# A change to a kernel

A Trainium2 kernel in raw Bass. Each change is traced through the code before it is run; then its result is given, and at the end why.

## The inputs

The reference program's inputs, by name, type and shape:

~~~text
L0_attn_hidden_states: float32 [4, 1024, 128]
L0_attn_W_in: float32 [512, 128]
L0_attn_W_out: float32 [128, 256]
L0_attn_conv_w_fwd: float32 [256, 4]
L0_attn_conv_b_fwd: float32 [256]
L0_attn_Wx_fwd: float32 [96, 256]
L0_attn_Wdt_fwd: float32 [256, 64]
L0_attn_bdt_fwd: float32 [256]
L0_attn_A_log_fwd: float32 [256, 16]
L0_attn_D_fwd: float32 [256]
L0_attn_conv_w_rev: float32 [256, 4]
L0_attn_conv_b_rev: float32 [256]
L0_attn_Wx_rev: float32 [96, 256]
L0_attn_Wdt_rev: float32 [256, 64]
L0_attn_bdt_rev: float32 [256]
L0_attn_A_log_rev: float32 [256, 16]
L0_attn_D_rev: float32 [256]
L0_ffn_weight: float32 [128, 128]
L0_ffn_ln_gamma: float32 [128]
L0_ffn_ln_beta: float32 [128]
~~~

## The kernel

This version passes the check below. Parts that the changes do not touch are left out, as marked.

~~~python
import concourse.bass as bass
from concourse import mybir
from contextlib import ExitStack
BATCH, SEQ, MODEL = 4, 1024, 128
INNER, STATES, TAPS, RANK = 256, 16, 4, 64
P = 128
DT = INNER // P
CHUNK = 512
CHUNKS = SEQ // CHUNK
TT = CHUNK // P
TILES = BATCH * SEQ // P
FWD, REV = 0, 1
GROUPS = ((FWD, 0), (FWD, 1), (REV, 1), (REV, 0))
NG = len(GROUPS)
RING = 4
QUAD, BLOCK = 4, 32
UNITS = STATES // QUAD * INNER // BLOCK // 2
TRANSPOSE_REV, COPY_REV = (4, 5), (5, 6)
# ... lines 19 to 24 left out
CLOSING = {"save": 3, "start sum": 3, "gate": 2, "output": 4, "residual": 5, "mean": 6, "deviation": 6,
           "scale": 8, "keep": 9, "transpose": 10, "affine": 13, "largest": 15}
EXPS_AFTER = ((2, 4, 6, 8, 10, 14, 14, 16, 18, 24, 24, 24, 26, 28, 30, 32),
              (2, 4, 6, 8, 10, 14, 14, 16, 18, 24, 24, 24, 26, 28, 30, 32),
              (2, 4, 6, 8, 10, 14, 15, 16, 18, 20, 22, 25, 26, 28, 30, 32),
              (2, 4, 6, 8, 10, 12, 14, 16, 18, 24, 24, 25, 26, 28, 30, 32))
B_AHEAD = 3
DA_BANKS = 3
STATE_QUADS = (((0, 1, 2, 3), (0, 3, 1, 2)),) * NG
TOKEN_QUADS = ((3,),) * NG
B_QUADS = STATES // QUAD - 1
DA_SLOTS = 4
# ... lines 37 to 44 stand in the diff
          (0, 1, 4, 5, 8, 9, 12, 14))
NPC = sum(len(units) for units in POOL_C)
NVC = NG * UNITS - NPC
LN1_EPS, LN2_EPS, QUANT_EPS, QB = 1e-5, 1e-3, 1e-5, 128.0
ROUND = 1.5 * 2.0 ** 23
EXP, SILU, SOFTPLUS = "exp_and_others", "silu_and_others", "softplus"
def half_of(n):
    return n // (UNITS // DT)
def place_of(n):
    return n % (UNITS // DT) // 2
def quad_of(s, n):
    return STATE_QUADS[s][half_of(n)][place_of(n)]
def by_token(s, n):
    return quad_of(s, n) in TOKEN_QUADS[s]
TOKEN_UNITS = tuple(tuple(n for n in range(UNITS) if by_token(s, n)) for s in range(NG))
TOKEN_HALVES = tuple((s, n, e) for s in range(NG) for n in TOKEN_UNITS[s] for e in range(2))
POOL_UNITS = tuple((s, n) for s in range(NG) for n in range(UNITS) if not by_token(s, n))
def token_half(b, s, n, e):
    return len(TOKEN_HALVES) * b + TOKEN_HALVES.index((s, n, e))
def scan_of_token_half(j):
    b, at = divmod(j, len(TOKEN_HALVES))
    s, n, e = TOKEN_HALVES[at]
    return 2 * (UNITS * (NG * b + s) + n) + e
def turned(b, s, k):
    return token_half(b, s, max(n for n in TOKEN_UNITS[s] if quad_of(s, n) == k), 1) + 1
def products(b, s, k, f=2):
    with_quad = [i for i in range(NG) if k in TOKEN_QUADS[i]]
    return 2 * QUAD * (2 * (len(with_quad) * b + sum(i < s for i in with_quad)) + (f if s in with_quad else 0))
# ... lines 73 to 78 left out
def scan_of_pool_unit(j):
    b, at = divmod(j, len(POOL_UNITS))
    s, n = POOL_UNITS[at]
    return 2 * (UNITS * (NG * b + s) + n)
def slot_of(n):
    return 2 * half_of(n) + n % 2
def column_block(n, e):
    return slice(BLOCK * (2 * (n % 2) + e), BLOCK * (2 * (n % 2) + e + 1))
# ... lines 87 to 100 left out
def build(nc, h, w_in, w_out, conv_w_f, conv_b_f, wx_f, wdt_f, bdt_f, alog_f, d_f,
# ... lines 102 to 109 left out
    with ExitStack() as ctx:
# ... lines 111 to 117 left out
        stack = sb("stack", [P, BLOCK])
        select = sb("select", [P, STATES // QUAD, P])
# ... lines 120 to 130 left out
        state_of = sb("state_of", [P, QUAD])
        neg_a = sb("neg_a", [P, DT, QUAD, 2, STATES // QUAD])
# ... lines 133 to 147 left out
        dt_rep, dtx_rep = step_rep[:, :, :, 0, :], step_rep[:, :, :, 1, :]
        bc_rep = sb("bc_rep", [P, 2, B_QUADS, 2, CHUNK])
        b_rep, c_rep = bc_rep[:, :, :, 0, :], bc_rep[:, :, :, 1, :]
# ... lines 151 to 155 left out
        b_cols = sb("b_cols", [P, 2, TT, QUAD])
        dbx_tok = {3: sb("dbx_tok", [P, TT, INNER, QUAD])[:, :, :, :]}
        da_sb = sb("da_sb", [P, DA_SLOTS, CHUNK])
# ... lines 159 to 170 left out
        half = sb("half", [P, TILES])
# ... lines 172 to 177 left out
        a_rows = xn[:, 0:2, :].rearrange("p t m -> p (t m)").rearrange("p (k i) -> p k i", i=QUAD)
        xn_t = step_rep[:, 0:DT].rearrange("p r e c t -> p (r e c t)")
        xhat_row = xhat[:, :, :].rearrange("p t m -> p (t m)")
        x1_last = bc_rep[:, 0].rearrange("p k c t -> p (k c t)").rearrange("p (j m) -> p j m", m=P)
# ... lines 182 to 184 left out
        mv_last = ch[:, 0, 1, 0:TILES * 2].rearrange("p (j s) -> p j s", s=2)
        rstd_last = ch[:, 1, 0, 0:TILES]
        bias_last = ch[:, 1, 1, 0:TILES]
        w_q_scaled = ch[:, 2, 0, 0:P]
        x1_rows = nc.dram_tensor("x1_rows", (P, TILES, P), f32).ap()
        xn_rows = nc.dram_tensor("xn_rows", (P, (BATCH - 1) * SEQ), f32).ap()
        bc_rows = nc.dram_tensor("bc_rows", (NG, STATES, 2, CHUNK), f32).ap()
        y_ps = pb("y_ps", [P, DT, CHUNK])
        da_ps = pb("da_ps", [P, DA_BANKS, CHUNK])
        c_ps = pb("c_ps", [P, 2, CHUNK])
        pre = pb("pre", [P, CHUNK])
        (w_in_in, conv_in, w_raw_in, weights_in, dt_cols_in, cols_in, ident_zero, ident_ready, pads_ready, raw_zero, half_ready, small_dve, select_ready, weights_ps,
         weights_sb, a_ps, a_log_ready, a_exp, a_ready, diag_ready, h_in_ready, h_res_ready, ht_ps, ht_sb, z_ps,
         z_raw, silu_z_ready, scaled_ready, w_conv_ps, w_conv_sb, conv_ps, conv_sb, xs_ready, x_dbl_ps, x_dbl_sb,
         u_ps, u_taken, dt_ready, dtx_ready, first_dtx, conv_b_in, h_first_in,
         rows_stored, dbx_ready, da_ready, scanned, carried, c_ps_ready, ch_vector,
         ch_pool, summed, y_saved, g_ready, o_ps, resid_ready, stats_ready, mv_ready,
         spread_ready, rstd_ready, bias_ready, x1_ready, x1_stored, x1_in, xn_ready, xn_ps, xn_sb, max_ready, all_max, ones_ready, limits_ready, clipped_pool,
         w_sum, w_sum_all, wq_ready, wq_scaled, bias_last_ready, clipped, out_ps, mv_last_ready,
         rstd_last_ready, final_ready, stored, g_half, last_spread, last_rstd, x1_sum, final_dve,
         dtx_t_ps, dbx_ps, xn_stored, xn_in) = [sem(n) for n in (
             "w_in_in conv_in w_raw_in weights_in dt_cols_in cols_in ident_zero ident_ready pads_ready raw_zero half_ready small_dve select_ready weights_ps "
             "weights_sb a_ps a_log_ready a_exp a_ready diag_ready h_in_ready h_res_ready ht_ps ht_sb z_ps "
             "z_raw silu_z_ready scaled_ready w_conv_ps w_conv_sb conv_ps conv_sb xs_ready x_dbl_ps x_dbl_sb "
             "u_ps u_taken dt_ready dtx_ready first_dtx conv_b_in h_first_in "
             "rows_stored dbx_ready da_ready scanned carried c_ps_ready ch_vector "
             "ch_pool summed y_saved g_ready o_ps resid_ready stats_ready mv_ready "
             "spread_ready rstd_ready bias_ready x1_ready x1_stored x1_in xn_ready xn_ps xn_sb max_ready all_max ones_ready limits_ready clipped_pool "
             "w_sum w_sum_all wq_ready wq_scaled bias_last_ready clipped out_ps mv_last_ready "
             "rstd_last_ready final_ready stored g_half last_spread last_rstd x1_sum final_dve "
             "dtx_t_ps dbx_ps xn_stored xn_in").split()]
        bc_in = [[sem(f"bc_in{half}_{k}") for k in range(B_QUADS)] for half in range(2)]
        tokens_scaled = {k: sem(f"tokens_scaled{k}") for k in (3,)}
        b_cols_in = [sem(f"b_cols_in{half}") for half in range(2)]
        step_in = [sem(f"step_in{r}") for r in range(2 * DT)]
        block = ctx.enter_context(nc.Block())
        def following(b, s):
            return (b, s + 1) if s + 1 < NG else (b + 1, 0)
        def before(b, s):
# ... lines 224 to 242 left out
        def chunk_of(s):
            c = GROUPS[s][1]
            return slice(c * CHUNK, (c + 1) * CHUNK)
        def in_scan_order(ap, s):
            return ap if GROUPS[s][0] == FWD else ap[:, ::-1]
        def last_bank(j):
            return (c_ps[:, 0, :], c_ps[:, 1, :], y_ps[:, 0, :], y_ps[:, 1, :],
                    da_ps[:, 0, :], da_ps[:, 1, :], da_ps[:, 2, :], pre[:])[j]
        LAST_ORDER = (0, 1, 2, 3, 4, 5, 7, 6)
        VECTOR_CLIPS, POOL_CLIPS = (0, 1), ((2, 3, 4, 5), (7, 6))
        ones, one_each = h_t[:, 0:P], w_raw[:]
        gamma, inverse, scale_out, scale, limit, minus_limit = (tiny[:, k:k + 1] for k in range(5, 11))
# ... lines 255 to 261 stand in the diff
            return CHUNK - 1 if GROUPS[s][0] == FWD else 0
        @block.sync
        def _(sp):
            directions = ((conv_w_f, conv_b_f, wx_f, wdt_f, bdt_f, alog_f, d_f),
                          (conv_w_r, conv_b_r, wx_r, wdt_r, bdt_r, alog_r, d_r))
            def per_channel(tile, source):
                return sp.dma_start(tile, source.rearrange("(a p) -> p a", p=P), allow_slow_non_contiguous=True)
            def load_step_weights(g):
                wx, wdt = directions[g][2:4]
                sp.dma_start(wx_raw[0:32, g, :], wx[RANK:RANK + 32, :]).then_inc(weights_in, 16)
                sp.dma_start(wx_raw[32:64, g, :], wx[RANK:RANK + 32, :]).then_inc(weights_in, 16)
                sp.dma_start(wx_raw[64:128, g, :], wx[0:RANK, :]).then_inc(weights_in, 16)
# ... lines 274 to 277 left out
            sp.dma_start(h_in[:, 0:TT, :], h_tiles[0][:, 0:TT, :]).then_inc(h_first_in, 16)
            sp.dma_start(h_in[:, TT:2 * TT, :], h_tiles[0][:, TT:2 * TT, :]).then_inc(h_in_ready, 16)
            per_channel(conv_b[:, FWD], conv_b_f).then_inc(conv_b_in, 16)
# ... lines 281 to 296 left out
            def store_rows(b, s):
                sp.wait_ge(x_dbl_sb, NG * b + s + 1)
                sp.dma_start(bc_rows[s].rearrange("n c t -> c n t"), x_dbl[0:2 * STATES, s % 2, :]).then_inc(rows_stored, 16)
            def load_step(b, s, r):
                group = NG * b + s
                if group == 0 and r < 2:
                    sp.wait_ge(first_dtx, 1)
                else:
                    sp.wait_ge(dtx_ready, group + 1)
                if group:
                    sp.wait_ge(da_ready, 2 * (UNITS * (group - 1) + last_of_slot(r) + 1))
                    sp.wait_ge(dbx_ready, pool_b(*before(b, s), last_of_slot(r) + 1))
                for e in range(2):
                    k = BLOCK * (2 * (r % 2) + e)
                    rows = step[k:k + BLOCK, r // 2].rearrange("p c t -> p (c t)")
                    sp.dma_start(step_rep[:, r, e].rearrange("p c t -> p (c t)"),
                                 rows.unsqueeze(1).to_broadcast([BLOCK, QUAD, 2 * CHUNK])).then_inc(step_in[r], 16)
            def load_bc(b, s, k):
                group = NG * b + s
                sp.wait_ge(rows_stored, 16 * (group + 1))
                if group >= 2:
                    sp.wait_ge(dbx_ready, pool_b(*before(b, s)))
                    sp.wait_ge(ch_pool, pool_c(*before(b, s)))
                rows = bc_rows[s, QUAD * k:QUAD * (k + 1)].rearrange("n c t -> n (c t)")
                sp.dma_start(bc_rep[:, s % 2, k].rearrange("p c t -> p (c t)"),
                             rows.unsqueeze(0).to_broadcast([BLOCK, QUAD, 2 * CHUNK])).then_inc(bc_in[s % 2][k], 16)
            def load_b_cols(b, s):
                group = NG * b + s
                sp.wait_ge(rows_stored, 16 * (group + 1))
                if group >= 2:
                    for k in TOKEN_QUADS[s]:
                        sp.wait_ge(tokens_scaled[k], products(*last_with(*before(*before(b, s)), k), k))
                first = min(TOKEN_QUADS[s])
                rows = bc_rows[s, QUAD * first:, 0, :]
                for t in range(TT):
                    sp.dma_start(b_cols[:, s % 2, t, QUAD * (first - 3):], rows[:, t * P:(t + 1) * P].rearrange("i p -> p i"),
                                 allow_slow_non_contiguous=True).then_inc(b_cols_in[s % 2], 16)
            def xn_columns(e):
                return slice(SEQ * (e // 2) + (1 - e % 2) * CHUNK, SEQ * (e // 2) + (2 - e % 2) * CHUNK)
            def store_xn(e):
# ... lines 337 to 345 left out
            def batch(b, first, last):
                for s in range(NG):
# ... lines 348 to 355 left out
                    if not (last and s == NG - 1):
                        store_rows(*nxt)
                        for k in range(B_QUADS):
                            load_bc(*nxt, k)
                        load_b_cols(*nxt)
# ... lines 361 to 369 left out
                        sp.wait_ge(x1_stored, 16 * (2 * BATCH - 2))
                        sp.dma_start(x1_last[:, 0:TILES - 2 * TT, :], x1_rows[:, 0:TILES - 2 * TT, :]).then_inc(x1_in, 16)
                    if last and s == NG - 1:
                        sp.wait_ge(dbx_ready, pool_b(b, s, UNITS // DT))
                        sp.wait_ge(da_ready, 2 * UNITS * group + UNITS)
                        sp.wait_ge(xn_stored, 16 * (2 * BATCH - 2))
                        sp.dma_start(xn_t[:, 0:(BATCH - 1) * SEQ], xn_rows).then_inc(xn_in, 16)
                    if s == NG - 1:
                        store_x1(b, 0)
                        if not last:
                            store_xn(2 * b)
                    if s == 0 and not first:
                        store_x1(b - 1, 1)
                        store_xn(2 * b - 1)
# ... lines 384 to 393 stand in the diff
            sp.wait_ge(x1_stored, 16 * (2 * BATCH - 1))
            sp.wait_ge(summed, UNITS * (NG * BATCH - 1) + 1)
            sp.dma_start(x1_latest, x1_rows[:, TILES - TT:, :]).then_inc(x1_in, 16)
            for c in range(len(LAST_PIECES)):
                if c == len(LAST_PIECES) - 1:
                    sp.wait_ge(final_dve, 1)
                else:
                    sp.wait_ge(final_ready, c + 1)
                sp.dma_start(out_tiles[:, piece_tiles(c), :], z_last[:, piece_tiles(c), :]).then_inc(stored, 16)
            sp.wait_ge(stored, 16 * len(LAST_PIECES))
        @block.gpsimd
        def _(pool):
# ... lines 406 to 412 left out
            nc.gpsimd.memset(half[:], -0.5).then_inc(half_ready, 1)
            pool.wait_ge(half_ready, 1)
            def times_b(b, s, n):
                group, r, k = NG * b + s, slot_of(n), quad_of(s, n)
                if place_of(n) == 0:
                    pool.wait_ge(step_in[r], 2 * 16 * (group + 1))
                if half_of(n) == 0:
                    pool.wait_ge(bc_in[s % 2][k], 16 * (group // 2 + 1))
                j = pool_b(b, s, n)
                if j >= DBX_RING:
                    pool.wait_ge(scanned, scan_of_pool_unit(j - DBX_RING) + 2)
                nc.gpsimd.tensor_tensor(dbx[:, j % DBX_RING], dtx_rep[:, r],
                                        b_rep[:, s % 2, k, :].unsqueeze(1).to_broadcast([P, 2, CHUNK]),
                                        ALU.mult).then_inc(dbx_ready, 1)
            def times_c(b, s, n):
                group, k = NG * b + s, quad_of(s, n)
                pool.wait_ge(bc_in[s % 2][k], 16 * (group // 2 + 1))
                pool.wait_ge(scanned, 2 * (UNITS * group + n + 1))
                if not (group == 0 and n < RING):
                    pool.wait_ge(summed, UNITS * group + n - RING + 1)
                nc.gpsimd.tensor_tensor(ch[:, n % RING], hs[:, n % RING],
                                        c_rep[:, s % 2, k, :].unsqueeze(1).to_broadcast([P, 2, CHUNK]),
                                        ALU.mult).then_inc(ch_pool, 1)
            def times_step(b, s):
                q = NG * b + s
                pool.wait_ge(dt_ready, q)
                pool.wait_ge(xs_ready, q + 1)
                if q:
                    for r in range(2 * DT):
                        pool.wait_ge(step_in[r], 2 * 16 * q)
                nc.gpsimd.tensor_tensor(dtx, dt, xs[:, s % 2], ALU.mult).then_inc(dtx_ready, 1)
            def both_norms(e):
# ... lines 445 to 453 left out
                nc.gpsimd.tensor_tensor(rstd[:].rearrange("p l t -> p (l t)"), spread_of[:].rearrange("p l t -> p (l t)"),
                                        half[:, 0:2 * TT], ALU.pow).then_inc(rstd_ready, 1)
                pool.wait_ge(rstd_ready, e + 1)
                nc.gpsimd.tensor_tensor(bias[:], rstd[:], neg_mean[:].unsqueeze(1).to_broadcast([P, 2, TT]),
                                        ALU.mult).then_inc(bias_ready, 1)
            def batch(b, first, last):
                for s in range(NG):
                    for n in range(UNITS):
                        if n - 1 in POOL_C[s]:
                            times_c(b, s, n - 1)
                        if n + B_AHEAD < UNITS:
                            if not by_token(s, n + B_AHEAD):
                                times_b(b, s, n + B_AHEAD)
                        elif not (last and s == NG - 1):
# ... lines 468 to 470 left out
                        if s == NG - 1 or (s == 0 and not first):
# ... lines 472 to 476 left out
            pool.wait_ge(u_taken, 2)
            pool.wait_ge(xs_ready, 1)
            nc.gpsimd.tensor_tensor(step[:, 1, 1, :], step[:, 1, 0, :], xs[:, 0, 1, :], ALU.mult).then_inc(dtx_ready, 1)
            for n in range(B_AHEAD):
                times_b(0, 0, n)
            def last_norms():
                pool.wait_ge(last_spread, 1)
                nc.gpsimd.tensor_tensor(rstd[:, 1, :], spread_of[:, 1, :], half[:, 0:TT], ALU.pow).then_inc(last_rstd, 1)
# ... lines 485 to 487 left out
                nc.gpsimd.tensor_tensor(rstd[:, 0, :], spread_of[:, 0, :], half[:, 0:TT], ALU.pow).then_inc(rstd_ready, 1)
# ... lines 489 to 497 left out
            for c in range(len(LAST_PIECES)):
# ... lines 499 to 503 left out
                nc.gpsimd.tensor_tensor(rstd_last[:, t], mv_last[:, t, 1], half[:, t],
                                        ALU.pow).then_inc(rstd_last_ready, 1)
        @block.scalar
        def _(act):
            nc.scalar.preload_act_table_set(SILU)
            def copy_ht(b, c):
                act.wait_ge(ht_ps, CHUNKS * b + c + 1)
                bank = c_ps[:, c, :] if isinstance(b, int) and b == 0 else pre[:]
                nc.scalar.copy(h_t[:, PAD + c * CHUNK:PAD + (c + 1) * CHUNK], bank).then_inc(ht_sb, 1)
            def copy_w_conv(g, half):
                act.wait_ge(w_conv_ps, 2 * g + half + 1)
                bank = y_ps[:, half, :] if g == FWD else pre[:]
                nc.scalar.copy(w_conv[:, g, 2 * half:2 * half + 2, :].rearrange("p k e -> p (k e)"), bank).then_inc(w_conv_sb, 1)
            def copy_z(b, j):
                a, c = divmod(j, CHUNKS)
# ... lines 519 to 522 left out
            def prepare(b, s, stage):
                q = NG * b + s
                g, c = GROUPS[s]
                par = s % 2
                zero = isinstance(q, int) and q == 0
                if stage in ("take conv0", "take conv1"):
                    a = int(stage[-1])
                    act.wait_ge(conv_ps, DT * q + a + 1)
                    if a == 0 and not (isinstance(q, int) and q < 2):
                        act.wait_ge(summed, UNITS * (q - 2) + 1)
                        act.wait_ge(dtx_ready, q - 1)
                    bank = c_ps[:, 0, :] if zero and a else pre[:]
                    nc.scalar.activation(xs[:, par, a, :], bank, ACT.Identity, bias=conv_b[:, g, a:a + 1]).then_inc(conv_sb, 1)
# ... lines 536 to 540 left out
                if stage == "copy x_dbl":
                    act.wait_ge(x_dbl_ps, q + 1)
                    if q >= 2:
                        act.wait_ge(u_ps, 2 * (q - 1))
                        act.wait_ge(rows_stored, 16 * (q - 1))
                        act.wait_ge(c_ps_ready, c_banks(*divmod(q - 1, NG)))
                    nc.scalar.copy(x_dbl[:, par, :], pre[:]).then_inc(x_dbl_sb, 1)
                if stage in ("take u0", "take u1"):
                    a = int(stage[-1])
                    act.wait_ge(u_ps, 2 * q + a + 1)
                    if q >= 2 and a == 0:
                        act.wait_ge(dt_ready, q - 1)
                    nc.scalar.activation(u[:, a], pre[:], ACT.Identity, bias=bdt[:, g, a:a + 1]).then_inc(u_taken, 1)
                if stage == "softplus":
                    act.wait_ge(u_taken, 2 * (q + 1))
                    if q:
                        for k in range(2 * DT):
                            act.wait_ge(step_in[k], 2 * 16 * q)
                        act.wait_ge(dtx_ready, q)
                        act.wait_ge(dtx_t_ps, 2 * q)
                    nc.scalar.preload_act_table_set(SOFTPLUS)
                    nc.scalar.activation(dt, u[:], ACT.Softplus).then_inc(dt_ready, 1)
                    nc.scalar.preload_act_table_set(EXP)
            def scale_tokens(b, s, f, n, order):
                group = NG * b + s
                quads, slots = order
                work = [(k, t, i) for k in quads if k in TOKEN_QUADS[s] for t in range(2) for i in range(QUAD)]
                at = slots.index(n)
                for m in range(len(work) * at // len(slots), len(work) * (at + 1) // len(slots)):
# ... lines 570 to 577 left out
                    nc.scalar.activation(dbx_tok[k][:, 2 * f + t, :, i], c_ps[:, 1, t * INNER:(t + 1) * INNER], ACT.Identity,
                                         scale=b_cols[:, s % 2, 2 * f + t, QUAD * (k - 3) + i:QUAD * (k - 3) + i + 1]
# ... lines 580 to 584 left out
            def keep_state(b, s, n):
                act.wait_ge(scanned, DT * (UNITS * (NG * b + s) + n + 2))
                nc.scalar.copy(carry[:, :, n:n + 2].rearrange("p e u -> p u e"),
                               hs[:, n % RING:n % RING + 2, :, last_column(s)]).then_inc(carried, 2)
            def normalise(b_e, h_e):
# ... lines 590 to 595 left out
                for j in range(TT):
                    nc.scalar.activation(xhat[:, j, :], resid[:, j, :], ACT.Identity, scale=rstd[:, 1, j:j + 1],
                                         bias=bias[:, 1, j:j + 1]).then_inc(xn_ready, 1)
            def keep_x1(b_e, h_e):
                e = 2 * b_e + h_e
                if e:
                    act.wait_ge(x1_stored, 16 * e)
                for j in range(TT):
                    nc.scalar.activation(xn[:, j, :], resid[:, j, :], ACT.Identity, scale=rstd[:, 0, j:j + 1],
                                         bias=bias[:, 0, j:j + 1]).then_inc(x1_ready, 1)
            def norm_out(b_e, h_e):
                e = 2 * b_e + h_e
                act.wait_ge(xn_ps, e + 1)
                col = (SEQ * b_e + (1 - h_e) * CHUNK)
                dst = xhat_row
                if b_e == BATCH - 1:
                    act.wait_ge(dbx_ready, pool_b(b_e, NG - 1, UNITS // DT))
# ... lines 613 to 618 stand in the diff
                    g, c = GROUPS[s]
# ... lines 620 to 643 stand in the diff
                            keep_state(b, s - 1, UNITS - 2)
                        if n == CLOSING["save"] and s == 1:
                            act.wait_ge(summed, UNITS * group)
                            nc.scalar.copy(y_fwd[:], y_ps[:]).then_inc(y_saved, 1)
                        if first and s == 0 and n in COPY_REV:
                            copy_w_conv(REV, COPY_REV.index(n))
                        for j in range(DT * CHUNKS):
                            if n == PROJECTIONS_READ[f"z{j}"] and s == j // 2:
                                copy_z(b, j)
                        if s == 2 and not last:
                            for c in range(CHUNKS):
                                if n == PROJECTIONS_READ[f"h{c}"]:
                                    copy_ht(b + 1, c)
                        if s == NG - 1 or (s == 0 and not first):
                            of, h_e = (b, 0) if s else (b - 1, 1)
                            if n == CLOSING["scale"]:
# ... lines 660 to 671 left out
                        for f in range(2):
                            if group == 0 and n in FIRST_TOKENS_SCALED[f][1]:
                                scale_tokens(b, s, f, n, FIRST_TOKENS_SCALED[f])
# ... lines 675 to 680 left out
            act.wait_ge(conv_b_in, 16)
# ... lines 682 to 684 left out
            act.wait_ge(conv_ps, 2)
            act.wait_ge(conv_sb, 1)
            nc.scalar.activation(xs[:, 0, 1, :], c_ps[:, 0, :], ACT.Silu, bias=conv_b[:, FWD, 1:2]).then_inc(xs_ready, 1)
            nc.scalar.preload_act_table_set(SOFTPLUS)
            act.wait_ge(dt_cols_in, 16 * 6)
            prepare(0, 0, "copy x_dbl")
            for a in range(DT):
                act.wait_ge(u_ps, a + 1)
                nc.scalar.activation(step[:, a, 0, :], c_ps[:, 1, :] if a else pre[:], ACT.Softplus,
                                     bias=bdt[:, FWD, a:a + 1]).then_inc(u_taken, 1)
            nc.scalar.preload_act_table_set(EXP)
# ... lines 696 to 704 stand in the diff
            act.wait_ge(dbx_ready, pool_b(BATCH, 0))
            nc.scalar.activation(xn_t[:, SEQ * (BATCH - 1):SEQ * (BATCH - 1) + CHUNK], da_ps[:, 2, :], ACT.Identity,
                                 scale=gamma_col[:], bias=beta_col[:]).then_inc(xn_sb, 1)
            act.wait_ge(bias_ready, 2 * BATCH)
            act.wait_ge(x1_stored, 16 * (2 * BATCH - 1))
            for j in range(TT):
                nc.scalar.activation(xn[:, j, :], pre[:, j * P:(j + 1) * P], ACT.Identity, scale=rstd[:, 0, j:j + 1],
                                     bias=bias[:, 0, j:j + 1]).then_inc(x1_ready, 1)
            for c in range(len(LAST_PIECES) - 1):
                act.wait_ge(bias_last_ready, c + 1)
                for j in LAST_PIECES[c]:
                    for t in range(TT):
                        m = j * TT + t
                        ins = nc.scalar.activation(z_last[:, m, :], last_bank(j)[:, t * P:(t + 1) * P], ACT.Identity,
                                                   scale=rstd_last[:, m:m + 1], bias=bias_last[:, m:m + 1])
                ins.then_inc(final_ready, 1)
        @block.vector
        def _(dve):
# ... lines 723 to 728 left out
            nc.vector.tensor_reduce(stack[:], ident[:].rearrange("p (d i) -> p d i", i=QUAD), X, ALU.add).then_inc(select_ready, 1)
            nc.vector.tensor_copy(select[:].rearrange("p k (d i) -> p k d i", i=QUAD),
                                  ident[:, STATES:2 * STATES].rearrange("p (k i) -> p k i", i=QUAD).unsqueeze(2)
                                  .to_broadcast([P, STATES // QUAD, BLOCK, QUAD])).then_inc(select_ready, 1)
            nc.vector.tensor_copy(spread.rearrange("p j (d i) -> p (j d) i", i=QUAD),
                                  ident[:].unsqueeze(2).to_broadcast([P, P, QUAD])).then_inc(select_ready, 1)
            nc.vector.tensor_reduce(state_of[:], ident[:].rearrange("p (d i) -> p i d", i=QUAD), X, ALU.add)
# ... lines 736 to 757 left out
            def copy_weights():
# ... lines 759 to 762 left out
                nc.vector.tensor_copy(wdt_t[:].rearrange("p g a m -> p (g a m)"), da_ps[:, 2, :]).then_inc(weights_sb, 1)
                dve.wait_ge(u_taken, 1)
                dve.wait_ge(conv_sb, 1)
                nc.vector.tensor_tensor(step[:, 0, 1, :], step[:, 0, 0, :], xs[:, 0, 0, :], ALU.mult).then_inc(first_dtx, 1)
                dve.wait_ge(weights_ps, 3)
                nc.vector.tensor_copy(wx_rev_t[:].rearrange("p a m -> p (a m)"), da_ps[:, 1, 0:DT * P]).then_inc(weights_sb, 1)
                nc.vector.tensor_copy(w_z_t[:], da_ps[:, 1, INNER:2 * INNER]).then_inc(weights_sb, 1)
            def own_states():
                dve.wait_ge(a_ps, 1)
                chained(nc.vector.tensor_tensor(a_rows, da_ps[:, 0, 0:QUAD * 2 * DT * STATES].rearrange("p (k i) -> p k i", i=QUAD),
                                                state_of[:].unsqueeze(1).to_broadcast([P, 2 * DT * STATES, QUAD]), ALU.mult))
                nc.vector.tensor_reduce(neg_a[:].rearrange("p a j g k -> p (a j g k)"), a_rows, X, ALU.add).then_inc(a_log_ready, 1)
            def constants():
                dve.wait_ge(a_exp, 1)
                nc.vector.tensor_scalar(neg_a[:], neg_a[:], -1.0, None, ALU.mult).then_inc(a_ready, 1)
# ... lines 778 to 781 left out
            def times_c(b, s, n):
                group = NG * b + s
                dve.wait_ge(c_ps_ready, c_banks(b, s, n - n % 2) + 1)
                dve.wait_ge(scanned, 2 * (UNITS * group + n + 1))
                if not (group == 0 and n < RING):
                    dve.wait_ge(summed, UNITS * group + n - RING + 1)
                nc.vector.tensor_tensor(ch[:, n % RING], hs[:, n % RING],
                                        c_ps[:, 0, :].unsqueeze(1).to_broadcast([P, 2, CHUNK]),
                                        ALU.mult).then_inc(ch_vector, 1)
            def times_c_pair(b, s, n):
                group = NG * b + s
                dve.wait_ge(c_ps_ready, c_banks(b, s, n - n % 2) + 1)
                dve.wait_ge(scanned, 2 * (UNITS * group + n + 2))
                if not (group == 0 and n < RING):
                    dve.wait_ge(summed, UNITS * group + n - RING + 2)
                nc.vector.tensor_tensor(ch[:, n % RING:n % RING + 2].rearrange("p u e t -> p (u e) t"),
                                        hs[:, n % RING:n % RING + 2].rearrange("p u e t -> p (u e) t"),
                                        c_ps[:, 0, :].unsqueeze(1).to_broadcast([P, 4, CHUNK]),
# ... lines 800 to 840 left out
            def batch(b, first, last):
                for s in range(NG):
                    group = NG * b + s
                    g, c = GROUPS[s]
                    starts = s in (0, 2)
                    for n in range(UNITS):
                        for e in range(2):
                            idx = UNITS * group + n
                            dve.wait_ge(da_ready, 2 * idx + e + 1)
                            factor, term = da_ps[:, (2 * n + e) % DA_BANKS, :], dbx[:, pool_b(b, s, n) % DBX_RING, e, :]
                            if by_token(s, n):
                                j = token_half(b, s, n, e)
                                dve.wait_ge(dbx_ps, j + 1)
                                factor, term = da_sb[:, j % DA_SLOTS, :], factor
                            if e == 0:
                                if not by_token(s, n):
# ... lines 857 to 859 left out
                                elif group:
# ... lines 861 to 863 left out
                                elif n < RING and not starts:
# ... lines 865 to 871 left out
                            nc.vector.tensor_tensor_scan(in_scan_order(hs[:, n % RING, e, :], s),
                                                         in_scan_order(factor, s), in_scan_order(term, s),
                                                         initial, ALU.mult, ALU.add).then_inc(scanned, 1)
                        closing = (b, 0) if s == NG - 1 else (b - 1, 1) if s == 0 and not first else None
# ... lines 876 to 883 left out
                        if not (first and s == 0 and n == 0):
# ... lines 885 to 887 left out
                            elif prev[2] not in POOL_C[prev[1]]:
# ... lines 889 to 891 left out
                        if n == CLOSING["gate"] and s == 0 and not first:
# ... lines 893 to 899 left out
                        if n == CLOSING["largest"] and s == 0 and not first:
# ... lines 901 to 930 left out
            chained(nc.vector.tensor_reduce(gamma, da_ps[:, 2, 0:P], X, ALU.max))
# ... lines 932 to 937 left out
            nc.vector.scalar_tensor_tensor(scale, inverse, QB, scale_out, ALU.mult, ALU.mult).then_inc(small_dve, 1)
# ... lines 939 to 944 left out
            nc.vector.tensor_scalar(w_q_scaled, w_q[:], scale, None, ALU.mult).then_inc(wq_scaled, 1)
            for j in VECTOR_CLIPS[1:]:
                clip(nc.vector, j).then_inc(clipped, 1)
            def last_statistics(c):
                for j in LAST_PIECES[c]:
# ... lines 950 to 952 left out
                done = sum(len(piece) for piece in LAST_PIECES[:c + 1])
# ... lines 954 to 966 left out
            for c in range(len(LAST_PIECES)):
# ... lines 968 to 970 left out
            last_bias(len(LAST_PIECES) - 1)
            dve.wait_ge(bias_last_ready, len(LAST_PIECES))
            for j in LAST_PIECES[-1]:
# ... lines 974 to 979 left out
        def _(pe):
            pe.wait_ge(ident_ready, 1)
            def transpose_scaled(g, half):
                pe.wait_ge(scaled_ready, 2 * g + half + 1)
                bank = y_ps[:, half, :] if g == FWD else pre[:]
                for k in range(2 * half, 2 * half + 2):
                    for a in range(DT):
                        at = ((k % 2) * DT + a) * P
                        ins = nc.tensor.transpose(bank[:, at:at + P], w_scaled[g][:, k, a, :], ident[:])
                ins.then_inc(w_conv_ps, 1)
            def transpose_weights():
# ... lines 991 to 996 left out
                for g in range(2):
                    for a in range(DT):
                        k = DT * g + a
                        ins = nc.tensor.transpose(da_ps[:, 2, k * P:(k + 1) * P], wdt_raw[:, g, a, :], ident[:])
                ins.then_inc(weights_ps, 1)
                for a in range(DT):
                    nc.tensor.transpose(da_ps[:, 1, a * P:(a + 1) * P], wx_raw[:, 1, a * P:(a + 1) * P], ident[:])
                for a in range(DT):
                    ins = nc.tensor.transpose(da_ps[:, 1, (DT + a) * P:(DT + a + 1) * P], w_in_raw[:, DT + a, :], ident[:])
# ... lines 1006 to 1008 left out
            def transpose_h(b, c):
                if c == 0 and isinstance(b, int) and b == 0:
                    pe.wait_ge(h_first_in, 16)
                elif c == 0 or (isinstance(b, int) and b == 0):
                    pe.wait_ge(h_in_ready, 16 * (b + 1))
                if c == 0:
                    if not (isinstance(b, int) and b == 0):
                        pe.wait_ge(z_raw, DT * CHUNKS * b)
                        pe.wait_ge(u_taken, 2 * (NG * b))
                elif not (isinstance(b, int) and b == 0):
                    pe.wait_ge(ht_sb, CHUNKS * b + c)
                bank = c_ps[:, c, :] if isinstance(b, int) and b == 0 else pre[:]
                for t in range(TT):
                    ins = nc.tensor.transpose(bank[:, t * P:(t + 1) * P], h_in[:, c * TT + t, :], ident[:])
                ins.then_inc(ht_ps, 1)
            def project_z(b, j, first=False):
                a, c = divmod(j, CHUNKS)
                if j == 0 and first:
                    pe.wait_ge(w_conv_sb, 4)
                elif j == 0:
                    pe.wait_ge(resid_ready, CHUNKS * b)
                elif j == 2:
                    pe.wait_ge(u_taken, 2 * (NG * b + 3))
# ... lines 1032 to 1035 left out
            def convolve(b, s, a, pre_before, taps=range(TAPS)):
                g, c = GROUPS[s]
                q = NG * b + s
                bank = pre[:]
                if a and not q:
                    bank = c_ps[:, 0, :]
# ... lines 1042 to 1045 left out
                elif taps[0] == 0 and q:
                    pe.wait_ge(conv_sb, DT * q)
                for k in taps:
                    at = c * CHUNK + (k if g == FWD else 2 * PAD - k)
                    ins = nc.tensor.matmul(bank, w_conv[:, g, k, a * P:(a + 1) * P], h_t[:, at:at + CHUNK],
# ... lines 1051 to 1059 left out
            def make_x_dbl(b, s, pre_before=None):
                g, c = GROUPS[s]
# ... lines 1062 to 1067 left out
            def replicate_a():
                pe.wait_ge(dt_cols_in, 16 * 6)
                for a in range(DT):
                    for j in range(QUAD):
                        at = (QUAD * a + j) * 2 * STATES
                        ins = nc.tensor.matmul(da_ps[:, 0, at:at + 2 * STATES], spread[:, j, :], a_log[:, :, a, :], start=True, stop=True)
                ins.then_inc(a_ps, 1)
            def make_u(b, s, a):
                q = NG * b + s
                bank = pre[:]
                if a == 0:
                    pe.wait_ge(x_dbl_sb, q + 1)
                elif isinstance(q, int) and q == 0:
                    bank = c_ps[:, 1, :]
                else:
                    pe.wait_ge(u_taken, 2 * q + 1)
                nc.tensor.matmul(bank, wdt_t[:, GROUPS[s][0], a, :], x_dbl[:, s % 2, :], start=True, stop=True).then_inc(u_ps, 1)
            def broadcast_c(b, s, n):
# ... lines 1086 to 1090 left out
                nc.tensor.matmul(c_ps[:, 0, :], select[:, quad_of(s, n), :], x_dbl[:, s % 2, :],
                                 start=True, stop=True).then_inc(c_ps_ready, 1)
            def add_units(b, s, n):
                wait_c_product(pe, b, s, n)
                wait_c_product(pe, b, s, n + 1)
                for m in (n, n + 1):
                    for e in range(2):
                        ins = nc.tensor.matmul(y_ps[column_block(m, e), half_of(m), :], stack[:], ch[:, m % RING, e, :],
                                               start=False, stop=place_of(m) == STATES // QUAD - 1 and s != 1)
                    ins.then_inc(summed, 1)
            def start_sum(b, s, first):
                g, c = GROUPS[s]
                if s == 0 and first:
                    pe.wait_ge(weights_sb, 2)
                    pe.wait_ge(diag_ready, 4)
                elif s == 0:
                    pe.wait_ge(g_ready, CHUNKS * b)
                elif s == 1:
                    pe.wait_ge(y_saved, b + 1)
                elif s == 3:
# ... lines 1111 to 1115 left out
            def output_product(b, h_e, last):
                e = 2 * b + h_e
                pe.wait_ge(g_ready, e + 1)
                if h_e == 0 and last:
                    pe.wait_ge(u_taken, 2 * NG * BATCH)
                elif h_e == 0:
                    pe.wait_ge(u_taken, 2 * (NG * (b + 1) + 1))
                elif last:
                    pe.wait_ge(xn_sb, e)
                else:
                    pe.wait_ge(u_taken, 2 * (NG * (b + 1) + 2))
# ... lines 1127 to 1132 left out
            def take_tokens(b, s, f):
                group = NG * b + s
                pe.wait_ge(dtx_ready, group + 1)
                if group == 0:
                    pe.wait_ge(first_dtx, 1)
                    pe.wait_ge(u_taken, 2)
# ... lines 1139 to 1147 left out
            def turn_tokens(b, s, n, e):
                group = NG * b + s
                half = 2 * n + e
                pe.wait_ge(tokens_scaled[quad_of(s, n)], products(b, s, quad_of(s, n)))
                pe.wait_ge(scanned, 2 * UNITS * group + half - DA_BANKS + 1)
                at = P * half_of(n) + BLOCK * (2 * (n % 2) + e)
                for t in range(TT):
                    ins = nc.tensor.transpose(da_ps[:, half % DA_BANKS, t * P:(t + 1) * P],
                                              dbx_tok[quad_of(s, n)][:, t, at:at + BLOCK, :].rearrange("p d i -> p (d i)"), ident[:])
                ins.then_inc(dbx_ps, 1)
            def transpose_norm(b, h_e):
# ... lines 1159 to 1162 left out
                elif h_e == 0:
# ... lines 1164 to 1169 left out
            def batch(b, first, last):
                before_conv = ((z_raw, DT * CHUNKS * b + 2), (z_raw, DT * CHUNKS * (b + 1)),
                               (ht_sb, CHUNKS * (b + 2)), (resid_ready, 2 * b + 1))
                before_x_dbl = ((xn_sb, 2 * b) if not first else None, None, None, (xn_sb, 2 * b + 1))
                for s in range(NG):
                    for n in range(UNITS):
# ... lines 1176 to 1187 left out
                        if s == NG - 1 or (s == 0 and not first):
# ... lines 1189 to 1193 left out
                        if first and s == 0 and n in TRANSPOSE_REV:
                            half = TRANSPOSE_REV.index(n)
                            pe.wait_ge(*((w_conv_sb, 2 + half) if half else (u_taken, 2 * 2)))
                            transpose_scaled(REV, half)
                        for j in range(DT * CHUNKS):
                            if n == PROJECTIONS[f"z{j}"] and s == j // 2:
                                project_z(b, j, first)
# ... lines 1201 to 1208 left out
                        if n == CLOSING["start sum"]:
                            start_sum(b, s, first)
                        if n % 2 and n >= 3:
                            add_units(b, s, n - 3)
                        if NG * b + s == 0 and n == FIRST_TOKENS_TAKEN:
# ... lines 1214 to 1218 left out
            def warm_up(times):
                for k in range(times):
                    nc.tensor.transpose(da_ps[:, 0, k % TT * P:(k % TT + 1) * P], ident[:], ident[:])
# ... lines 1222 to 1237 left out
            convolve(0, 1, 0, (u_taken, 2))
# ... lines 1239 to 1252 left out
            def start_last(j):
                if j == LAST_PIECES[-1][0]:
# ... lines 1255 to 1266 left out
            pe.wait_ge(scanned, 2 * UNITS * NG * BATCH)
# ... lines 1268 to 1270 left out
            for t in range(TT):
                ins = nc.tensor.transpose(da_ps[:, 2, t * P:(t + 1) * P], xhat[:, t, :], ident[:])
# ... lines 1273 to 1279 left out
            nc.tensor.matmul(da_ps[:, 2, 0:P], ones, one_each, start=True, stop=True).then_inc(all_max, 1)
            start_last(7)
            pe.wait_ge(wq_scaled, 1)
            for i, j in enumerate(LAST_ORDER):
# ... lines 1284 to 1289 left out
                bank = last_bank(j)
                for t in range(TT):
                    k = (j * TT + t) * P
                    ins = nc.tensor.matmul(bank[:, t * P:(t + 1) * P], xn_t[:, k:k + P], w_q_scaled, start=False, stop=t == TT - 1)
# ... lines 1294 to 1312 left out
~~~

## The check

Each version is built for the chip and then run in the instruction-level simulator with its race detector on. The run must end, and the outputs must be finite and agree with the reference within bounds. A version can fail by a data race, a semaphore race, a deadlock, NaN or inf, wrong values, a read of memory that it has not written, or a refusal by the build. The simulator fills memory that was never written with NaN and refuses most reads of bytes that still belong to an earlier tile.

## Change 1, to the kernel above

~~~diff
--- before.py
+++ after.py
@@ -37,8 +37,8 @@
 DBX_RING = 4
 TOKENS_TAKEN = (10, 0)
 TOKENS_SCALED = (((3, 2), (12, 13, 14, 15)), ((2, 3), (0, 1, 2, 3, 4)))
-FIRST_TOKENS_TAKEN = 1
-FIRST_TOKENS_SCALED = (((3,), (0, 1)), ((3,), (2, 3)))
+FIRST_TOKENS_TAKEN = 2
+FIRST_TOKENS_SCALED = (((3,), (1, 2)), ((3,), (3, 4)))
 POOL_C = ((0, 1, 3, 8, 9, 12, 13),
           (0, 2, 4, 5, 8, 9, 12, 13),
           (0, 1, 4, 5, 9, 12, 13),
@@ -255,7 +255,7 @@
         def clip(eng, j):
             t = slice(j * CHUNK, (j + 1) * CHUNK)
             return eng.tensor_scalar(xn_t[:, t], xn_t[:, t], limit, minus_limit, ALU.min, ALU.max)
-        LAST_PIECES = ((0, 1), (2, 3), (4, 5), (7,), (6,))
+        LAST_PIECES = ((0,), (1,), (2, 3), (4, 5), (7,), (6,))
         def piece_tiles(c):
             return slice(min(LAST_PIECES[c]) * TT, (max(LAST_PIECES[c]) + 1) * TT)
         def last_column(s):
@@ -384,10 +384,11 @@
             store_rows(0, 0)
             load_bc(0, 0, 0)
             load_step(0, 0, 0)
+            sp.wait_ge(step_in[0], 16)
             load_step(0, 0, 1)
-            load_b_cols(0, 0)
             for k in range(1, B_QUADS):
                 load_bc(0, 0, k)
+            load_b_cols(0, 0)
             for r in (2, 3):
                 load_step(0, 0, r)
             batches(sp, batch)
@@ -613,6 +614,25 @@
                     dst = xn_t[:, col:col + CHUNK]
                 nc.scalar.activation(dst, pre[:], ACT.Identity,
                                      scale=gamma_col[:], bias=beta_col[:]).then_inc(xn_sb, 1)
+            def exponential(b, s, half):
+                group, g = NG * b + s, GROUPS[s][0]
+                unit, e = divmod(half, 2)
+                bank = da_ps[:, half % DA_BANKS, :]
+                if by_token(s, unit):
+                    j = token_half(b, s, unit, e)
+                    bank = da_sb[:, j % DA_SLOTS, :]
+                    if j >= DA_SLOTS:
+                        act.wait_ge(scanned, scan_of_token_half(j - DA_SLOTS) + 1)
+                elif half >= DA_BANKS:
+                    act.wait_ge(scanned, 2 * UNITS * group + half - DA_BANKS + 1)
+                elif group:
+                    same_bank = max(k for k in range(2 * UNITS) if k % DA_BANKS == half)
+                    act.wait_ge(scanned, 2 * UNITS * (group - 1) + same_bank + 1)
+                r, k = slot_of(unit), quad_of(s, unit)
+                if place_of(unit) == 0 and e == 0:
+                    act.wait_ge(step_in[r], 2 * 16 * (group + 1))
+                nc.scalar.activation(bank, dt_rep[:, r, e, :], ACT.Exp,
+                                     scale=neg_a[:, half_of(unit), 2 * (unit % 2) + e, g, k:k + 1]).then_inc(da_ready, 1)
             def batch(b, first, last):
                 for s in range(NG):
                     group = NG * b + s
@@ -620,24 +640,8 @@
                     if not first and s == 0:
                         nc.scalar.preload_act_table_set(EXP)
                     for n in range(UNITS):
-                        for half in range(EXPS_AFTER[s][n - 1] if n else 0, EXPS_AFTER[s][n]):
-                            unit, e = divmod(half, 2)
-                            bank = da_ps[:, half % DA_BANKS, :]
-                            if by_token(s, unit):
-                                j = token_half(b, s, unit, e)
-                                bank = da_sb[:, j % DA_SLOTS, :]
-                                if j >= DA_SLOTS:
-                                    act.wait_ge(scanned, scan_of_token_half(j - DA_SLOTS) + 1)
-                            elif half >= DA_BANKS:
-                                act.wait_ge(scanned, 2 * UNITS * group + half - DA_BANKS + 1)
-                            elif not (first and s == 0):
-                                same_bank = max(k for k in range(2 * UNITS) if k % DA_BANKS == half)
-                                act.wait_ge(scanned, 2 * UNITS * (group - 1) + same_bank + 1)
-                            r, k = slot_of(unit), quad_of(s, unit)
-                            if place_of(unit) == 0 and e == 0:
-                                act.wait_ge(step_in[r], 2 * 16 * (group + 1))
-                            nc.scalar.activation(bank, dt_rep[:, r, e, :], ACT.Exp,
-                                                 scale=neg_a[:, half_of(unit), 2 * (unit % 2) + e, g, k:k + 1]).then_inc(da_ready, 1)
+                        for half in range(EXPS_AFTER[s][n - 1] if n else 0 if group else 2, EXPS_AFTER[s][n]):
+                            exponential(b, s, half)
                         if n % 2 and n >= 3 and s in (0, 2):
                             keep_state(b, s, n - 3)
                         elif n == 1 and s in (1, 3):
@@ -696,9 +700,11 @@
             act.wait_ge(a_log_ready, 1)
             nc.scalar.activation(neg_a[:], neg_a[:], ACT.Exp).then_inc(a_exp, 1)
             prepare(0, 1, "take conv0")
+            act.wait_ge(a_ready, 1)
+            for half in range(2):
+                exponential(0, 0, half)
             prepare(0, 1, "silu")
             nc.scalar.preload_act_table_set(EXP)
-            act.wait_ge(a_ready, 1)
             act.wait_ge(cols_in, 16 * 4)
             batches(act, batch)
             act.wait_ge(xn_ps, 2 * BATCH)
~~~

### Trace

1. Hunks in the order of the diff.
 - `FIRST_TOKENS_TAKEN` goes 1 to 2. `FIRST_TOKENS_SCALED` goes from slots (0,1),(2,3) to (1,2),(3,4). Touches `c_ps[:, 1]`, `dbx_tok[3]`, `tokens_scaled[3]`, `dtx_t_ps`, group 0 only.
 - `LAST_PIECES` goes from five to six pieces. Touches `z_last`, `final_ready`, `bias_last_ready`, `rstd_last_ready`, `stored`.
 - In the sync prologue, `sp.wait_ge(step_in[0], 16)` is added after `load_step(0, 0, 0)`. `load_b_cols(0, 0)` moves after the `load_bc` loop.
 - `exponential(b, s, half)` is cut out of the scalar loop. `not (first and s == 0)` becomes `elif group`.
 - The loop start becomes `0 if group else 2` at n = 0.
 - Halves 0 and 1 of group 0 are issued before `prepare(0, 1, "silu")`, with the `a_ready` wait moved ahead of them.

2. First tokens. Is the scaled count still whole? `work` for f has quads (3,), t in 0..1, i in 0..3, so 8 items. Two slots: at = 0 gives items 0..3, at = 1 gives 4..7. So f = 0 yields 8 by n = 2 and f = 1 yields 16 by n = 4. `products(0, 0, 3)` is 2*4*(0+2) = 16, which agrees.
 The first token unit has quad 3 at place 3, so n = 6. Its halves 12 and 13 come out at scalar n = 5 (`EXPS_AFTER[0][5]` = 14), after the scaling at n = 4. `turn_tokens` for unit 6, e = 0 waits for `scanned` 12-3+1 = 10, which is units 0 to 4. The exponentials up to half 9 are issued by scalar n = 4 (value 10). At n = 4 those exponentials precede the scaling and wait only for `scanned` 6 and 7.
 The body under `n == FIRST_TOKENS_TAKEN` is left out, as are the waits of `scale_tokens`. Both sides move by one slot, and no printed line closes a cycle.

3. Last pieces. Do the counts agree? The scalar loop covers pieces 0..4 and gives `final_ready` 5. Sync waits for c+1 for c = 0..4 and for `final_dve` at c = 5. `stored` ends at 16*6 and is awaited as `16 * len(LAST_PIECES)`. Slices for (0,) and (1,) are tiles 0:4 and 4:8, then 8:16, 16:24, 28:32 and 24:28, which cover 32 tiles once. `bias_last_ready` is awaited as `len(LAST_PIECES)`. The last piece is still (6,). Pool's loop uses the same length. Some bodies are left out; the printed counts follow the tuple.

4. The new sync wait. `load_step(0, 0, 0)` takes `group == 0 and r < 2`, waits for `first_dtx` 1, then runs `for e in range(2)`. Each trip issues one DMA with `.then_inc(step_in[r], 16)`: e = 0 fills `step_rep[:, 0, 0]` from partitions 0..31 of `step`, and e = 1 fills `step_rep[:, 0, 1]` from partitions 32..63. Between the two there is no wait.
 So both are in flight on `step_in[0]`, whose value after group 0's two DMAs is 32, when sync reaches `sp.wait_ge(step_in[0], 16)`.

5. Which increment meets 16? The question is whether the first DMA's completion is ordered before the second's. The Trainium skill's page "DMA: Bandwidth & Descriptors" states that completion is not FIFO per issuing engine. It also states that two DMAs in flight sharing one semaphore can fill each other's count. Each DMA posts its share as separate engine increments, or partly at once from the sequencer. Thus 16 can be reached by e = 0 alone, by e = 1 alone, or by a mixture.
 No later printed line selects one of them. The wait is one that different increments can meet, on every schedule of the program.

6. Does another printed wait on this semaphore do the same? Scalar waits `2 * 16 * (group + 1)`, which is 32 in group 0. Pool `times_b` waits 32 as well, and `softplus` and `times_step` wait `2 * 16 * q`. All need both DMAs of a group. The next group's `load_step` waits for `da_ready` of `last_of_slot(r)`, and those exponentials come behind the full count. So the new 16 is the only half-way threshold on `step_in`.
 Does data depend on it? `load_step(0, 0, 1)` reads `step` rows 64..127 at column 0 and writes `step_rep[:, 1]`, neither touched by r = 0. The wait merely paces the queue. That removes a data hazard but not the ambiguous threshold, since a semaphore race needs no data behind it.

7. `load_b_cols` moved. It waits for `rows_stored` 16, already awaited by `load_bc(0, 0, 0)`. It writes `b_cols[:, 0]` with four DMAs on `b_cols_in[0]`. The reader of these columns is `scale_tokens`, now from n = 1. Sync reaches it without needing scalar's n = 1, because the `load_bc` calls of group 0 have no further waits. Closed.

8. Early exponentials. For half = 0, unit 0 has quad 0, not a token quad, so bank `da_ps[:, 0]`. Half 1 uses `da_ps[:, 1]`. Half 0 waits for `step_in[0]` 32, and both exponentials read `dt_rep[:, 0, e]`.
 `neg_a` is written by `constants` with `a_ready`, awaited immediately before. `da_ps[:, 0]` was written by `replicate_a` and read in `own_states`. The chain `a_log_ready`, `a_exp`, `a_ready` puts that read first.
 `da_ps[:, 1]` held the weights read in `copy_weights`. The order of the calls on vector is left out, so its place before `a_ready` cannot be traced.
 Table: `preload_act_table_set(EXP)` precedes the `neg_a` Exp. "take conv0" is Identity, and the SILU stage comes later and is followed by EXP again. Closed.

9. Could moving silu behind these deadlock? The exponentials need `step_in[0]`, which needs `first_dtx`, which needs `u_taken` 1 and `conv_sb` 1, both raised earlier by scalar. They also need `a_ready`, which follows `a_exp`, issued earlier. None of these printed waits needs group 1's silu.

10. Counts of `da_ready`. Before the batch, 2. At group 0, n = 0 the range is `range(2, 2)`, empty. At n = 1 it is 2..3, and the group ends at 32. At later groups n = 0 starts at 0. `elif group` equals the old test. No half is repeated or lost.

11. Weighing. The certain fault is the wait for 16 on `step_in[0]` with two unordered DMAs of 16 each in flight. It is met in the prologue before any batch. The possible ones, the unseen token waits and the bank 1 handover, rank below it and have no printed line against them. The forecast is a semaphore race reported at `sp.wait_ge(step_in[0], 16)`. The remaining chance is that the detector regards the two DMAs of one queue as ordered.

Verdict before the run: it fails with a semaphore race (chance of passing: 12 in 100).

### Result

The version failed with a semaphore race.

~~~text
SemaphoreRace: SP (I-86) waits for semaphore $200 step_in0 >= 16, which can be met by SP (I-83) (incremented it to 16) and also by SP (I-84) (incremented it to 32): on hardware the wait may pass after either.
~~~

## Trying a fix

Steps 4 and 5 found this: I-83 and I-84 are the two DMAs of `load_step(0, 0, 0)`, raising `step_in0` to 16 and 32 without mutual order before the added wait. The repair must count both, as the other `step_in` waits do, keeping the pacing; hence 32.

~~~diff
--- before.py
+++ after.py
@@ -385,5 +385,5 @@
             load_bc(0, 0, 0)
             load_step(0, 0, 0)
-            sp.wait_ge(step_in[0], 16)
+            sp.wait_ge(step_in[0], 2 * 16)
             load_step(0, 0, 1)
             for k in range(1, B_QUADS):
~~~

At 32 the wait needs both DMAs of group 0, and the next increment of `step_in[0]` is issued by sync after the wait, so no other increment can meet it. Both DMAs are already issued and nothing they need lies behind the wait, so no deadlock follows. The remaining risk is a fault hidden so far: the handover of `da_ps[:, 1]` to the early exponential of half 1, or the moved token waits, which rest on left-out lines. Chance of passing: 80 in 100.

The patched version passed the check.

The pass bears out the cause: with the threshold at 32 no race is reported, and the hidden faults that the forecast feared did not show; the patched version was not run on a chip. The patch cures the fault and keeps the pacing. It gives up any overlap of the two `load_step(0, 0, 0)` DMAs with those of `load_step(0, 0, 1)`. The change's other hunks were not tested alone. No other printed `step_in` wait needs mending.

## Why change 1 failed

For a wait for at least a count, an increment it did not count, and that can fill a counted one's share, is safe only if ordered after the wait or after the counted increments; the second DMA's is neither. The Trainium skill's page "DMA: Bandwidth & Descriptors" gives the ground: only the full count shows that all data landed. Before the change, the printed waits on `step_in[0]` asked for multiples of 32.

A chip would likely not be harmed (not run). The next call behind the wait is `load_step(0, 0, 1)`, which reads `step` partitions 64 to 127, already covered by `first_dtx`, and writes `step_rep[:, 1]`. The later prologue loads have their own waits on `rows_stored` or `dtx_ready`. The consumers of `step_rep[:, 0]` still wait for 32. The early pass would only change pacing.

The trace in hindsight. The forecast was right. Steps 4 and 5 decided it and hold. Step 6 rightly found that the printed data accesses do not depend on the wait.

The result settles step 11's doubt for these two DMAs of one queue: the detector does not take their increments of `step_in[0]` as ordered. Step 2 rests partly on the left-out waits of `scale_tokens` and the left-out body under `n == FIRST_TOKENS_TAKEN`, step 3 on left-out piece bodies, and step 8 left the order of `copy_weights` against `a_ready` open. The patched version keeps those edits and passed, so the check found no fault in them together. That does not fill in the open steps, and it says nothing about a chip.

To carry over. When a wait for at least a count is added on a semaphore, count every increment that can fill a counted one's share and is ordered neither after the wait nor after the increments already counted. A threshold that leaves out an increment that can fill a counted one's share in this way can be met by different increments, here those of the two DMAs of one helper call, even if the wait only paces a queue.
